# Stage A prologue: first activation block and first down-projection weight loaded, split and multiplied in four k-chunks, rope-key weight loaded and split in four k-chunks, with the first block's latents peeled out of the TensorE loop

A Trainium2 kernel in raw Bass, reviewed for correctness before it was run.

## The reference

~~~python
import numpy as np
import jax
import jax.numpy as jnp
def _softmax(x, axis=-1):
    return jax.nn.softmax(x, axis=axis)
def _gelu(x):
    return jax.nn.gelu(x, approximate=True)
def _silu(x):
    return jax.nn.silu(x)
def _sigmoid(x):
    return jax.nn.sigmoid(x)
def _layernorm(x, axis=-1, eps=1e-05):
    m = jnp.mean(x, axis=axis, keepdims=True)
    v = jnp.var(x, axis=axis, keepdims=True)
    return (x - m) / jnp.sqrt(v + eps)
def _scatter_add(tgt, idx, src, axis=0):
    return tgt.at[idx].add(src)
def _segment_sum(src, seg, n):
    return jax.ops.segment_sum(src, seg, n)
kernel_name = 'mk_seq_postln_d1_jaxref_r8_838479'
def setup_inputs(seed: int=0):
    np.random.seed(seed)
    _w = jnp.asarray
    def _L0_attn_setup():
        import jax, jax.numpy as jnp
        import numpy as np
        HIDDEN = 512
        N_HEADS = 32
        KV_HEADS = 8
        HEAD_DIM = 128
        LOW_RANK = 64
        TOP_K_ROPE = 32
        ROPE_THETA = 10000.0
        B, S = (2, 256)
        GROUPS = N_HEADS // KV_HEADS
        _half = HEAD_DIM // 2
        _m = np.ones(_half, dtype=bool)
        _m[:TOP_K_ROPE] = False
        _m = np.concatenate([_m, _m])
        NOPE_MASK = np.tile(_m, KV_HEADS)
        ROPE_IDX = jnp.asarray(np.where(~NOPE_MASK)[0])
        NOPE_IDX = jnp.asarray(np.where(NOPE_MASK)[0])
        R_DIM = int((~NOPE_MASK).sum())
        C_DIM = LOW_RANK * KV_HEADS
        def _rope_tables(seq_len, dtype):
            inv_freq = 1.0 / ROPE_THETA ** (np.arange(0, HEAD_DIM, 2, dtype=np.float32) / HEAD_DIM)
            pos = np.arange(seq_len, dtype=np.float32)
            freqs = np.outer(pos, inv_freq)
            emb = np.concatenate([freqs, freqs], axis=-1)
            return (jnp.asarray(np.cos(emb), dtype), jnp.asarray(np.sin(emb), dtype))
        def _rotate_half(x):
            x1, x2 = (x[..., :HEAD_DIM // 2], x[..., HEAD_DIM // 2:])
            return jnp.concatenate([-x2, x1], axis=-1)
        key = jax.random.key(seed)
        ks = jax.random.split(key, 7)
        s = 0.02
        return {'hidden_states': jax.random.normal(ks[0], (B, S, HIDDEN), jnp.float32), 'Wq': jax.random.normal(ks[1], (N_HEADS * HEAD_DIM, HIDDEN), jnp.float32) * s, 'Wkr': jax.random.normal(ks[2], (R_DIM, HIDDEN), jnp.float32) * s, 'Wdk': jax.random.normal(ks[3], (C_DIM, HIDDEN), jnp.float32) * s, 'Wupk': jax.random.normal(ks[4], (KV_HEADS * HEAD_DIM - R_DIM, C_DIM), jnp.float32) * s, 'Wupv': jax.random.normal(ks[5], (KV_HEADS * HEAD_DIM, C_DIM), jnp.float32) * s, 'Wo': jax.random.normal(ks[6], (HIDDEN, N_HEADS * HEAD_DIM), jnp.float32) * s}
    _L0_attn_in = _L0_attn_setup()
    def _L0_ffn_setup():
        import jax, jax.numpy as jnp
        import numpy as np
        GROUP = 64
        def dequant_q40(w, s, out_features, in_features):
            msb = w >> 4
            lsb = (w & 15 ^ 8) - 8
            g = jnp.concatenate([msb, lsb], axis=1).reshape(-1, GROUP)
            deq = g.astype(s.dtype) * s[:, None]
            return deq.reshape(out_features, in_features)
        key = jax.random.key(seed)
        ks = jax.random.split(key, 7)
        dim, hidden = (512, 1376)
        B, S = (2, 256)
        def packed(k, din, dout):
            return jax.random.randint(k, (din * dout // GROUP // 2, GROUP), -128, 128, dtype=jnp.int32)
        def scales(k, din, dout):
            return (jax.random.uniform(k, (din * dout // GROUP,), dtype=jnp.float32) + 0.5) * 0.01
        x = jax.random.normal(ks[0], (B, S, dim), dtype=jnp.float32)
        w1 = packed(ks[1], dim, hidden)
        s1 = scales(ks[2], dim, hidden)
        w2 = packed(ks[3], hidden, dim)
        s2 = scales(ks[4], hidden, dim)
        w3 = packed(ks[5], dim, hidden)
        s3 = scales(ks[6], dim, hidden)
        return {'x': x, 'w1': w1, 's1': s1, 'w2': w2, 's2': s2, 'w3': w3, 's3': s3}
    _L0_ffn_in = _L0_ffn_setup()
    _d = {'L0_attn_hidden_states': _L0_attn_in['hidden_states'], 'L0_attn_Wq': _L0_attn_in['Wq'], 'L0_attn_Wkr': _L0_attn_in['Wkr'], 'L0_attn_Wdk': _L0_attn_in['Wdk'], 'L0_attn_Wupk': _L0_attn_in['Wupk'], 'L0_attn_Wupv': _L0_attn_in['Wupv'], 'L0_attn_Wo': _L0_attn_in['Wo'], 'L0_ffn_w1': _L0_ffn_in['w1'], 'L0_ffn_s1': _L0_ffn_in['s1'], 'L0_ffn_w2': _L0_ffn_in['w2'], 'L0_ffn_s2': _L0_ffn_in['s2'], 'L0_ffn_w3': _L0_ffn_in['w3'], 'L0_ffn_s3': _L0_ffn_in['s3']}
    _x0 = _d['L0_attn_hidden_states']
    _d['L0_attn_hidden_states'] = jax.random.normal(jax.random.fold_in(jax.random.key(seed), 1), (2, 1024, 512), dtype=_x0.dtype)
    del _x0
    return _d
def reference(L0_attn_hidden_states, L0_attn_Wq, L0_attn_Wkr, L0_attn_Wdk, L0_attn_Wupk, L0_attn_Wupv, L0_attn_Wo, L0_ffn_w1, L0_ffn_s1, L0_ffn_w2, L0_ffn_s2, L0_ffn_w3, L0_ffn_s3):
    def _L0_attn_ref(hidden_states, Wq, Wkr, Wdk, Wupk, Wupv, Wo):
        import jax, jax.numpy as jnp
        import numpy as np
        HIDDEN = 512
        N_HEADS = 32
        KV_HEADS = 8
        HEAD_DIM = 128
        LOW_RANK = 64
        TOP_K_ROPE = 32
        ROPE_THETA = 10000.0
        B, S = (2, 256)
        GROUPS = N_HEADS // KV_HEADS
        _half = HEAD_DIM // 2
        _m = np.ones(_half, dtype=bool)
        _m[:TOP_K_ROPE] = False
        _m = np.concatenate([_m, _m])
        NOPE_MASK = np.tile(_m, KV_HEADS)
        ROPE_IDX = jnp.asarray(np.where(~NOPE_MASK)[0])
        NOPE_IDX = jnp.asarray(np.where(NOPE_MASK)[0])
        R_DIM = int((~NOPE_MASK).sum())
        C_DIM = LOW_RANK * KV_HEADS
        def _rope_tables(seq_len, dtype):
            inv_freq = 1.0 / ROPE_THETA ** (np.arange(0, HEAD_DIM, 2, dtype=np.float32) / HEAD_DIM)
            pos = np.arange(seq_len, dtype=np.float32)
            freqs = np.outer(pos, inv_freq)
            emb = np.concatenate([freqs, freqs], axis=-1)
            return (jnp.asarray(np.cos(emb), dtype), jnp.asarray(np.sin(emb), dtype))
        def _rotate_half(x):
            x1, x2 = (x[..., :HEAD_DIM // 2], x[..., HEAD_DIM // 2:])
            return jnp.concatenate([-x2, x1], axis=-1)
        bsz, q_len, _ = hidden_states.shape
        dt = hidden_states.dtype
        q = (hidden_states @ Wq.T).reshape(bsz, q_len, N_HEADS, HEAD_DIM).transpose(0, 2, 1, 3)
        k_r0 = hidden_states @ Wkr.T
        key_flat = jnp.zeros((bsz, q_len, KV_HEADS * HEAD_DIM), dt).at[..., ROPE_IDX].set(k_r0)
        k = key_flat.reshape(bsz, q_len, KV_HEADS, HEAD_DIM).transpose(0, 2, 1, 3)
        cos, sin = _rope_tables(q_len, dt)
        cos, sin = (cos[None, None], sin[None, None])
        q = q * cos + _rotate_half(q) * sin
        k = k * cos + _rotate_half(k) * sin
        k_r = k.transpose(0, 2, 1, 3).reshape(bsz, q_len, KV_HEADS * HEAD_DIM)[..., ROPE_IDX]
        c_kv = hidden_states @ Wdk.T
        k_c = c_kv @ Wupk.T
        v = (c_kv @ Wupv.T).reshape(bsz, q_len, KV_HEADS, HEAD_DIM).transpose(0, 2, 1, 3)
        key_full = jnp.zeros((bsz, q_len, KV_HEADS * HEAD_DIM), dt).at[..., NOPE_IDX].set(k_c).at[..., ROPE_IDX].set(k_r)
        k = key_full.reshape(bsz, q_len, KV_HEADS, HEAD_DIM).transpose(0, 2, 1, 3)
        k = jnp.repeat(k, GROUPS, axis=1)
        v = jnp.repeat(v, GROUPS, axis=1)
        scale = 1.0 / jnp.sqrt(jnp.asarray(HEAD_DIM, dt))
        scores = jnp.einsum('bhqd,bhkd->bhqk', q, k) * scale
        causal = jnp.tril(jnp.ones((q_len, q_len), bool))
        scores = jnp.where(causal[None, None], scores, jnp.asarray(-1000000000.0, dt))
        attn = jax.nn.softmax(scores, axis=-1)
        out = jnp.einsum('bhqk,bhkd->bhqd', attn, v)
        out = out.transpose(0, 2, 1, 3).reshape(bsz, q_len, N_HEADS * HEAD_DIM)
        return out @ Wo.T
    def _L0_ffn_ref(x, w1, s1, w2, s2, w3, s3):
        import jax, jax.numpy as jnp
        import numpy as np
        GROUP = 64
        def dequant_q40(w, s, out_features, in_features):
            msb = w >> 4
            lsb = (w & 15 ^ 8) - 8
            g = jnp.concatenate([msb, lsb], axis=1).reshape(-1, GROUP)
            deq = g.astype(s.dtype) * s[:, None]
            return deq.reshape(out_features, in_features)
        dim = x.shape[-1]
        hidden = w1.shape[0] * w1.shape[1] * 2 // dim
        W1 = dequant_q40(w1, s1, hidden, dim)
        W3 = dequant_q40(w3, s3, hidden, dim)
        W2 = dequant_q40(w2, s2, dim, hidden)
        a = jnp.einsum('bsd,hd->bsh', x, W1)
        b = jnp.einsum('bsd,hd->bsh', x, W3)
        h = jax.nn.silu(a) * b
        return jnp.einsum('bsh,dh->bsd', h, W2)
    x = L0_attn_hidden_states
    x = _layernorm(x + _L0_attn_ref(x, L0_attn_Wq, L0_attn_Wkr, L0_attn_Wdk, L0_attn_Wupk, L0_attn_Wupv, L0_attn_Wo), axis=-1)
    x = _layernorm(x + _L0_ffn_ref(x, L0_ffn_w1, L0_ffn_s1, L0_ffn_w2, L0_ffn_s2, L0_ffn_w3, L0_ffn_s3), axis=-1)
    return x
_drawn_inputs = setup_inputs
def setup_inputs(seed=0):
    import zlib
    import numpy as np
    out = dict(_drawn_inputs(seed))
    spreads = {}
    factors = {'L0_attn_Wq': 8.0, 'L0_attn_Wkr': 8.0, 'L0_attn_Wupk': 8.0}
    for name, (base, spread) in spreads.items():
        noise = np.random.default_rng([zlib.crc32(name.encode()), seed]).standard_normal(out[name].shape)
        drawn = base * np.exp(spread * noise) if base else spread * noise
        out[name] = jnp.asarray(drawn.astype(out[name].dtype))
    for name, factor in factors.items():
        out[name] = (out[name] * factor).astype(out[name].dtype)
    return out
~~~

## The kernel before

This version passed the check below.

Parts that the change does not touch are left out, as marked.

~~~python
from contextlib import ExitStack
import numpy as np
import concourse.bass as bass
from concourse import mybir
F32 = mybir.dt.float32
F32R = mybir.dt.float32r
BF16 = mybir.dt.bfloat16
I32 = mybir.dt.int32
ALU = mybir.AluOpType
ACT = mybir.ActivationFunctionType
B, S, D = 2, 1024, 512
HEADS, KV, HD = 32, 8, 128
GQ = HEADS // KV
GROUPS = B * KV
C = 512
F = 1376
P = 128
DC = D // P
TB = 512
NBLK = B * S // TB
QT = S // P
FT = (F + P - 1) // P
HI, LO = 0, 1
PASSES = ((HI, HI), (HI, LO), (LO, HI))
SCALE = float(1.0 / np.sqrt(np.float32(HD)))
MASKED = -1.0e30
EPS = 1e-5
CELLS = QT * GQ
LAG = 3
S_RING = 4
PT_UNITS = 4
UNITS = 12
def pieces(c):
    i = c // GQ
    first = c if i < 4 else 16 + 2 * (c - 16)
    out = [(first, 0, min(4, i + 1))]
    if i >= 4:
        out.append((first + 1, 4, i - 3))
    return out
PIECES = 48
def unit_of(i, j0):
    return i if i < 4 else 4 + 2 * (i - 4) + j0 // 4
UNIT_TILE = [0, 1, 2, 3, 4, 4, 5, 5, 6, 6, 7, 7]
FILL = [('pv', 6, -1, 0), ('wo', 5, -1, 1), ('q1', 0, 0, 2), ('pv', 7, -1, 3), ('wo', 6, -1, 5),
# ... lines 45 to 48 left out
ROOM = [29, 8, 9, 6, 5, 8, 12, 11, 10, 9, 7, 8, 8, 8, 9, 8, 9, 9, 11, 12, 8, 12, 12, 9, 13, 10, 12, 11, 13, 13,
# ... lines 50 to 52 left out
ACT_ORDER = (("take", 0, "q", "normalise", 1, "exp", "weights"),
# ... lines 54 to 56 left out
DVE_ORDER = (("q", "max", "take", 0, 1),
# ... lines 58 to 60 left out
PE_ORDER = (("scores", "fill", "fill", 0, "fill", 1),
# ... lines 62 to 64 left out
SHARES = ((1,), (0, 1), (1, 1.25, 1))
def products(kind, a):
    return 3 * (a + 1) if kind == "pv" else 12
def done_of(done, kind, a):
    return next((s for n, s in done.items() if FILL[n][:2] == (kind, a)), None)
def spread():
    steps, n, at, done = [[] for _ in range(CELLS)], 0, 0, {}
    for s in range(CELLS):
        room = ROOM[s] if s < CELLS - 1 else 10 ** 6
        while n < len(FILL) and FILL[n][3] <= s and room:
            kind, a, _g, _s = FILL[n]
# ... lines 76 to 85 left out
SPREAD = spread()
DONE_AT = {n: s for s in range(CELLS) for n, _a, b in SPREAD[s] if b == products(*FILL[n][:2])}
# ... lines 88 to 113 left out
def bank_before(n, turn):
    shift, bank = 0, n % 2
    while True:
        n -= 1
        if n < 0:
# ... lines 119 to 121 left out
            n, shift = len(FILL) - 1, shift - 1
        if n % 2 == bank and valid(n, turn):
            return FILL[n][0], FILL[n][1], FILL[n][2] + shift
def program(nc, x, xT, wqT, wkrT, wdkT, wupkT, wupvT, woT, w13p, s13p, w2p, s2p, cosT, sinT, shifts, out):
    xs_d = nc.dram_tensor("xs_d", [NBLK, P, 2, DC, TB], F32).ap()
    k_d = nc.dram_tensor("k_d", [GROUPS // 4, 4, P, 2, S], F32).ap()
    v_d = nc.dram_tensor("v_d", [GROUPS, P, QT, 2, HD], F32).ap()
    y_d = nc.dram_tensor("y_d", [B, QT, P, D], F32).ap()
    x1_d = nc.dram_tensor("x1_d", [NBLK, 4, P, D], F32).ap()
    stage_a(nc, x, xT, wkrT, wdkT, wupkT, wupvT, cosT, sinT, xs_d, k_d, v_d, y_d)
    stage_b(nc, wqT, woT, cosT, sinT, xs_d, k_d, v_d, y_d)
    stage_c(nc, w13p, s13p, w2p, s2p, shifts, y_d, x1_d, out)
def words(ap):
    return ap.bitcast(F32)
def three_pass(nc, out, pairs, first=0, end=None):
    every = [(lhsT(a), rhs(b)) for lhsT, rhs in pairs for a, b in PASSES]
    for n in range(first, len(every) if end is None else end):
        ins = nc.tensor.matmul(out, *every[n], start=(n == 0), stop=(n == len(every) - 1))
    return ins
def stage_a(nc, x, xT, wkrT, wdkT, wupkT, wupvT, cosT, sinT, xs_d, k_d, v_d, y_d):
    with ExitStack() as ctx:
        def sb(name, shape, dt):
            return ctx.enter_context(nc.sbuf_tensor(name, shape, dt))
        def sem(name):
            return ctx.enter_context(nc.semaphore(name))
        raw = sb("a_raw", [P, 2, DC, 512], F32)
        wdk = sb("a_wdk", [P, 2, DC, 512], F32R)
        wkr = sb("a_wkr", [P, 2, DC, 512], F32R)
        wupk = sb("a_wupk", [P, 2, DC, 512], F32R)
        wupv = sb("a_wupv", [P, 2, 2, DC, 512], F32R)
        xraw = sb("a_xraw", [P, DC, TB], F32)
        xs = sb("a_xs", [P, 2, 2, DC, TB], F32R)
        cs = sb("a_cs", [P, 2, DC, TB], F32R)
        cosk = sb("a_cos", [P, S], F32)
        sink = sb("a_sin", [P, S], F32)
        rt = sb("a_rt", [P, 4, TB], F32)
        kf = sb("a_kf", [P, 2, TB], F32)
        ks = sb("a_ks", [P, 4, 2, TB], F32R)
        vs = sb("a_vs", [P, 2, 4, 2, HD], F32R)
        nop = sb("a_nop", [P, 2], F32)
        RING = 5
        bank = [ctx.enter_context(nc.psum_tensor(f"a_ps{i}", [P, TB], F32)) for i in range(RING)]
        w_in = [sem("a_w_in0"), sem("a_w_in1")]
        tab_in, x_in = sem("a_tab_in"), sem("a_x_in")
        w_hi, w_lo = sem("a_w_hi"), sem("a_w_lo")
        wdk_lo = sem("a_wdk_lo")
        x_hi, x_lo = sem("a_x_hi"), sem("a_x_lo")
        mm = sem("a_mm")
        bank_free = sem("a_bank_free")
        part_hi = sem("a_part_hi")
        rope_t, rope_done = sem("a_rope_t"), sem("a_rope_done")
        kr_lo = sem("a_kr_lo")
        k_out, xs_out, y_out = sem("a_k_out"), sem("a_xs_out"), sem("a_y_out")
        v_out = [sem("a_v_out0"), sem("a_v_out1")]
        MM0, FREE0, KRLO0, XLO0, OUT0 = 20, RING, 2, 1, 1
        WEIGHTS = [(wdkT, None, wdk), (wkrT, None, wkr), (wupkT, None, wupk), (wupvT, 0, wupv), (wupvT, 1, wupv)]
        NW = len(WEIGHTS)
        CG, RG, NG, VG, GROUPS_A = 0, 4, 8, 12, 20
        def weight_part(n):
            _s, half, w = WEIGHTS[n]
            return (lambda p: w[:, p]) if half is None else (lambda p: w[:, half, p])
        block = ctx.enter_context(nc.Block())
        @block.sync
        def _(sp):
            sp.dma_start(xraw[:], xT[0]).then_inc(x_in, 16)
            for n, (src, half, _w) in enumerate(WEIGHTS):
                if n == 2:
                    sp.wait_ge(wdk_lo, 1)
                if n >= 3:
                    sp.wait_ge(w_lo, n - 2)
                s = src if half is None else src[:, :, half * 512:half * 512 + 512]
                sp.dma_start(raw[:, n % 2], s).then_inc(w_in[n % 2], 16)
                if n == 1:
                    for g in range(4):
                        sp.dma_start(cosk[32 * g:32 * g + 32, :], cosT[0:32, :]).then_inc(tab_in, 16)
                        sp.dma_start(sink[32 * g:32 * g + 32, :], sinT[64:96, :]).then_inc(tab_in, 16)
            def block_of(t, last):
                sp.wait_ge(x_lo, t + 1 + XLO0)
                if not last:
                    sp.dma_start(xraw[:], xT[t + 1]).then_inc(x_in, 16)
                sp.dma_start(xs_d[t], words(xs[:, t % 2])).then_inc(xs_out, 16)
                for n in range(8):
                    quad, part = n // 2 % 2, 2 * (n % 2) + n // 4
                    if n < 4:
                        sp.wait_ge(kr_lo, 4 * t + n + 1 + KRLO0)
                    else:
                        sp.wait_ge(bank_free, GROUPS_A * t + NG + (n - 4) + 1 + FREE0)
                    sp.dma_start(k_d[(t // 2) * 2 + quad, part, :, :, bass.ds((t % 2) * TB, TB)],
                                 words(ks[:, n % 4])).then_inc(k_out, 16)
                for n in range(8):
                    sp.wait_ge(bank_free, GROUPS_A * t + VG + n + 1 + FREE0)
                    sp.dma_start(
                        v_d[bass.ds((t // 2) * KV + 4 * (n % 2), 4), :, (t % 2) * 4 + n // 2]
                        .rearrange("g p l d -> p g (l d)"),
                        words(vs[:, n % 2]).rearrange("p g l d -> p g (l d)")).then_inc(v_out[n % 2], 16)
            with sp.Fori(0, NBLK - 1) as t:
                block_of(t, False)
            sp.dma_start(y_d.rearrange("b i p d -> (b i p) d"), x.rearrange("b s d -> (b s) d")).then_inc(y_out, 16)
            block_of(NBLK - 1, True)
            sp.wait_ge(xs_out, 16 * NBLK + OUT0)
            sp.wait_ge(k_out, 16 * 8 * NBLK + OUT0)
            for p in range(2):
                sp.wait_ge(v_out[p], 16 * 4 * NBLK + OUT0)
            sp.wait_ge(y_out, 16)
        @block.gpsimd
        def _(pool):
            pool.sem_inc(x_lo, XLO0)
            pool.sem_inc(kr_lo, KRLO0)
            for n in range(1, NW):
                pool.wait_ge(w_hi, n + 1)
                w = weight_part(n)
                nc.gpsimd.tensor_tensor(w(LO), raw[:, n % 2], w(HI), ALU.subtract).then_inc(w_lo, 1)
            def rope_lo(t):
                for n in range(4):
                    pool.wait_ge(part_hi, GROUPS_A * t + RG + n + 1)
                    nc.gpsimd.tensor_tensor(ks[:, n, LO], kf[:, n % 2], ks[:, n, HI], ALU.subtract).then_inc(kr_lo, 1)
            with pool.Fori(0, NBLK) as t:
                rope_lo(t)
        @block.scalar
        def _(act):
            act.sem_inc(xs_out, OUT0)
            act.sem_inc(k_out, OUT0)
            act.sem_inc(v_out[0], OUT0)
            act.sem_inc(v_out[1], OUT0)
            def weight_hi(n):
                act.wait_ge(w_in[n % 2], 16 * (n // 2 + 1))
                w = weight_part(n)
                nc.scalar.activation(w(HI), raw[:, n % 2], ACT.Copy).then_inc(w_hi, 1)
            def x_split(t):
                if type(t) is not int:
                    act.wait_ge(xs_out, 16 * (t - 1) + OUT0)
                    nc.scalar.copy(nop[:, 0:1], cosk[:, 0:1])
                    act.wait_ge(x_in, 16 * t + 16)
                    nc.scalar.copy(nop[:, 1:2], cosk[:, 0:1])
                else:
                    act.wait_ge(x_in, 16 * t + 16)
                nc.scalar.activation(xs[:, t % 2, HI], xraw[:], ACT.Copy).then_inc(x_hi, 1)
            def block_of(t, first, last):
                for m in range(DC):
                    act.wait_ge(mm, GROUPS_A * t + CG + m + 1 + MM0)
                    nc.scalar.activation(cs[:, HI, m], bank[(CG + m) % RING][:], ACT.Copy).then_inc(part_hi, 1)
                if first:
                    weight_hi(3)
                    weight_hi(4)
                act.wait_ge(k_out, 16 * 8 * t + OUT0)
                for n in range(4):
                    act.wait_ge(rope_done, 4 * t + n + 1)
                    nc.scalar.activation(ks[:, n, HI], kf[:, n % 2], ACT.Copy).then_inc(part_hi, 1)
                if not last:
                    x_split(t + 1)
                act.wait_ge(k_out, 16 * (8 * t + 4) + OUT0)
                for n in range(4):
                    act.wait_ge(mm, GROUPS_A * t + NG + n + 1 + MM0)
                    nc.scalar.activation(ks[:, n, HI], bank[(NG + n) % RING][:], ACT.Copy).then_inc(part_hi, 1)
                for n in range(8):
                    act.wait_ge(mm, GROUPS_A * t + VG + n + 1 + MM0)
                    act.wait_ge(v_out[n % 2], 16 * (4 * t + n // 2) + OUT0)
                    nc.scalar.activation(vs[:, n % 2, :, HI, :],
                                         bank[(VG + n) % RING][:].rearrange("p (g d) -> p g d", g=4), ACT.Copy).then_inc(part_hi, 1)
            x_split(0)
            for n in range(3):
                weight_hi(n)
            block_of(0, True, False)
            with act.Fori(1, NBLK - 1) as t:
                block_of(t, False, False)
            block_of(NBLK - 1, False, True)
        @block.vector
        def _(dve):
            dve.sem_inc(bank_free, FREE0)
            def x_split(t):
                dve.wait_ge(x_hi, t + 1)
                nc.vector.tensor_tensor(xs[:, t % 2, LO], xraw[:], xs[:, t % 2, HI], ALU.subtract).then_inc(x_lo, 1)
            def block_of(t, last):
                for m in range(DC):
                    dve.wait_ge(part_hi, GROUPS_A * t + CG + m + 1)
                    nc.vector.tensor_tensor(cs[:, LO, m], bank[(CG + m) % RING][:], cs[:, HI, m],
                                            ALU.subtract).then_inc(bank_free, 1)
                dve.wait_ge(tab_in, 16 * 8)
                cos_t, sin_t = (w[:, bass.ds((t % 2) * TB, TB)] for w in (cosk, sink))
                for quad in range(2):
                    if quad == 1:
                        dve.wait_ge(rope_done, 4 * t + 2)
                    for k in range(2):
                        g = RG + 2 * quad + k
                        dve.wait_ge(mm, GROUPS_A * t + g + 1 + MM0)
                        nc.vector.tensor_tensor(rt[:, 2 * k], bank[g % RING][:], cos_t, ALU.mult).then_inc(rope_t, 1)
                        nc.vector.tensor_tensor(rt[:, 2 * k + 1], bank[g % RING][:], sin_t, ALU.mult)\
                            .then_inc(bank_free, 1)
                    dve.wait_ge(rope_t, 4 * t + 2 * quad + 2)
                    dve.wait_ge(bank_free, GROUPS_A * t + RG + 2 * quad + 2 + FREE0)
                    for k, (a, b, op) in enumerate(((0, 3, ALU.subtract), (2, 1, ALU.add))):
                        dve.wait_ge(kr_lo, 4 * t + 2 * quad + k + 1)
                        nc.vector.tensor_tensor(kf[:, k], rt[:, a], rt[:, b], op).then_inc(rope_done, 1)
                if not last:
                    x_split(t + 1)
                for n in range(4):
                    dve.wait_ge(part_hi, GROUPS_A * t + NG + n + 1)
                    nc.vector.tensor_tensor(ks[:, n, LO], bank[(NG + n) % RING][:], ks[:, n, HI],
                                            ALU.subtract).then_inc(bank_free, 1)
                for n in range(8):
                    dve.wait_ge(part_hi, GROUPS_A * t + VG + n + 1)
                    nc.vector.tensor_tensor(vs[:, n % 2, :, LO, :],
                                            bank[(VG + n) % RING][:].rearrange("p (g d) -> p g d", g=4),
                                            vs[:, n % 2, :, HI, :], ALU.subtract).then_inc(bank_free, 1)
            x_split(0)
            dve.wait_ge(w_hi, 1)
            nc.vector.tensor_tensor(wdk[:, LO], raw[:, 0], wdk[:, HI], ALU.subtract).then_inc(wdk_lo, 1)
            with dve.Fori(0, NBLK - 1) as t:
                block_of(t, False)
            block_of(NBLK - 1, True)
        @block.tensor
        def _(pe):
            pe.sem_inc(mm, MM0)
            def group(t, g, pairs):
                pe.wait_ge(bank_free, GROUPS_A * t + g + 1)
                three_pass(nc, bank[g % RING][:], pairs).then_inc(mm, 1)
            def project(w, m, src):
                return [(lambda p, k=k: w(p)[:, k, m * P:(m + 1) * P], lambda p, k=k: src[:, p, k]) for k in range(DC)]
            with pe.Fori(0, NBLK) as t:
                pe.wait_ge(x_lo, t + 1 + XLO0)
                pe.wait_ge(wdk_lo, 1)
                for m in range(4):
                    group(t, CG + m, project(weight_part(0), m, xs[:, t % 2]))
                pe.wait_ge(w_lo, 1)
                for m in range(4):
                    group(t, RG + m, project(weight_part(1), m, xs[:, t % 2]))
                pe.wait_ge(w_lo, 2)
                pe.wait_ge(bank_free, GROUPS_A * t + CG + 4 + FREE0)
                for m in range(4):
                    group(t, NG + m, project(weight_part(2), m, cs))
                pe.wait_ge(w_lo, NW - 1)
                for n in range(8):
                    w, tt = weight_part(3 + n % 2), n // 2
                    group(t, VG + n, [(lambda p, k=k: cs[:, p, k, tt * P:(tt + 1) * P], lambda p, k=k: w(p)[:, k])
                                      for k in range(DC)])
def stage_b(nc, wqT, woT, cosT, sinT, xs_d, k_d, v_d, y_d):
    with ExitStack() as ctx:
        def sb(name, shape, dt):
            return ctx.enter_context(nc.sbuf_tensor(name, shape, dt))
        def sem(name):
            return ctx.enter_context(nc.semaphore(name))
        xs = sb("b_xs", [P, 2, DC, TB], F32R)
        kt = sb("b_kt", [P, 2, S], F32R)
        vt = sb("b_vt", [P, QT, 2, HD], F32R)
        wraw = sb("b_wraw", [P, 2, 512], F32)
        wq = sb("b_wq", [P, GQ, 2, DC, HD], F32R)
        wo = sb("b_wo", [P, GQ, 2, D], F32R)
        qs = sb("b_qs", [P, 2, GQ, 2, TB], F32R)
        sw = sb("b_sw", [P, TB], F32)
        qf = sb("b_qf", [P, TB], F32)
        cosq = sb("b_cos", [P, S], F32)
        sinq = sb("b_sin", [P, S], F32)
        mask = sb("b_mask", [P, S], BF16)
        ident = sb("b_ident", [P, P], F32)
# ... lines 376 to 383 left out
        sps = [ctx.enter_context(nc.psum_tensor(f"b_sps{i}", [P, S], F32)) for i in range(2)]
        tps = [ctx.enter_context(nc.psum_tensor(f"b_tps{i}", [P, 4, P], F32)) for i in range(2)]
        bank = [ctx.enter_context(nc.psum_tensor(f"b_ps{i}", [P, 512], F32)) for i in range(2)]
        tab_in, masked = sem("b_tab_in"), sem("b_masked")
        k_in, v_in, xs_in = sem("b_k_in"), sem("b_v_in"), sem("b_xs_in")
        w_in = [sem("b_w_in0"), sem("b_w_in1")]
        w_hi, w_lo = sem("b_w_hi"), sem("b_w_lo")
        y_in, y_out = [sem("b_y_in0"), sem("b_y_in1")], [sem("b_y_out0"), sem("b_y_out1")]
        s_done = sem("b_s_done")
# ... lines 393 to 403 left out
        LAST = GROUPS - 1
        WPG = 8
        def thru(c):
            return pieces(c)[-1][0] + 1 if c >= 0 else pieces(c + CELLS)[-1][0] + 1 - PIECES
        def cell_at(step, it, turn):
            if step >= 0:
                return (it, step) if turn != "end" and step < CELLS else None
            return (it - 1, step + CELLS) if turn != "first" else None
        def scores_width(i):
            w = P * (i + 1)
            return [(0, max(w, 256))] if w <= 512 else [(0, w // 2), (w // 2, w)]
        def both_banks(ps, i):
            w = P * (i + 1)
            return ps[:, 0:w] if w <= 512 else ps[:, :].rearrange("p (b n) -> p b n", b=2)[:, :, 0:w // 2]
        def like_banks(ap, i):
            return ap if i < 4 else ap.rearrange("p (b n) -> p b n", b=2)
        def steps_of(turn):
            return range(CELLS) if turn != "end" else range(max(DONE_AT[n] for n in DONE_AT if FILL[n][2] < 0) + 3)
        def turns(engine, turn_of):
            turn_of(0, "first")
            with engine.Fori(1, LAST) as it:
                turn_of(it, "loop")
            turn_of(LAST, "last")
            turn_of(GROUPS, "end")
        WO_SPLIT = [DONE_AT[next(n for n, f in enumerate(FILL) if f[:2] == ("wo", 7))] + 1 + h for h in range(GQ)]
        WQ_SPLIT = [max(DONE_AT[n] for n, f in enumerate(FILL) if f[:2] == ("q1", 3)) + 1 + h for h in range(GQ)]
        WO_LOADS = [s - 4 for s in WO_SPLIT]
        WQ_LOADS = [max(WO_SPLIT[2 + h % 2] + 1, s - 4) if h < 2 else WQ_SPLIT[h - 2] + 1
                    for h, s in enumerate(WQ_SPLIT)]
        block = ctx.enter_context(nc.Block())
        @block.sync
        def _(sp):
            def load_wq(it, h):
                sp.wait_ge(w_lo, WPG * it + h + 1)
                sp.dma_start(wraw[:, h % 2].rearrange("p (k m) -> p k m", k=DC), wqT[(it % KV) * GQ + h])\
                    .then_inc(w_in[h % 2], 16)
            def load_wo(it, h):
                sp.wait_ge(w_lo, WPG * it + 4 + h + 1)
                sp.dma_start(wraw[:, h % 2], woT[(it % KV) * GQ + h]).then_inc(w_in[h % 2], 16)
            def load_k(it):
                for part in range(4):
# ... lines 445 to 448 left out
            def load_xs(it, blk):
                sp.dma_start(words(xs[:]), xs_d[(it // KV) * 2 + blk]).then_inc(xs_in, 16)
            def load_y(it, i):
                sp.wait_ge(y_out[i % 2], 16 * (4 * it + i // 2) + YO0)
# ... lines 453 to 456 left out
            def turn_of(it, turn):
                for step in steps_of(turn):
# ... lines 459 to 471 left out
                    for _n, kind, a, g in finished(step, turn, 2):
                        if kind == "wo":
                            store_y(it + g, a)
                            if a + 2 < QT:
                                load_y(it + g, a + 2)
                            elif turn != "end":
                                load_y(it + g + 1, a + 2 - QT)
                    if turn != "end" and step in WO_LOADS:
# ... lines 480 to 483 left out
            for k in range(DC):
                sp.dma_start(words(xs[:, :, k]), xs_d[0, :, :, k]).then_inc(x0_in[k] if k < DC - 1 else xs_in, 16)
            load_wq(0, 1)
            sp.dma_start(sinq[:], sinT).then_inc(tab_in, 16)
            sp.dma_start(cosq[:], cosT).then_inc(tab_in, 16)
            load_wq(0, 2)
            load_wq(0, 3)
# ... lines 491 to 497 left out
            for p in range(2):
                sp.wait_ge(y_out[p], 16 * 4 * GROUPS + YO0)
        @block.gpsimd
        def _(pool):
            pool.sem_inc(w_lo, WL0)
            pool.sem_inc(q_lo, QLO0)
            nc.gpsimd.memset(mask[:], 0.0).then_inc(masked, 1)
            nc.gpsimd.memset(ident[:], 0.0).then_inc(masked, 1)
            pool.wait_ge(masked, 2)
            nc.gpsimd.affine_select(out=mask[:, S - P:S], in_=mask[:, S - P:S], compare_op=ALU.is_ge, fill=MASKED,
                                    base=0, pattern=[[-1, P]], channel_multiplier=1).then_inc(masked, 1)
            nc.gpsimd.affine_select(out=ident[:], in_=ident[:], compare_op=ALU.not_equal, fill=1.0,
                                    base=0, pattern=[[-1, P]], channel_multiplier=1).then_inc(masked, 1)
            def times_sin(it, blk, h):
                pool.wait_ge(sw_done, 2 * (8 * it + 4 * blk + h + 1))
                nc.gpsimd.tensor_tensor(sw[:], sw[:], sinq[:, blk * TB:blk * TB + TB], ALU.mult).then_inc(sin_done, 1)
            def split_q(it, blk, h):
                pool.wait_ge(q_hi, 8 * it + 4 * blk + h + 1)
                nc.gpsimd.tensor_tensor(qs[:, blk, h, LO], qf[:], qs[:, blk, h, HI], ALU.subtract).then_inc(q_lo, 1)
            def split_wq(it, h):
                pool.wait_ge(w_hi, WPG * it + h + 1)
                nc.gpsimd.tensor_tensor(wq[:, h, LO].rearrange("p k m -> p (k m)"), wraw[:, h % 2],
                                        wq[:, h, HI].rearrange("p k m -> p (k m)"), ALU.subtract).then_inc(w_lo, 1)
            def split_wo(it, h):
                pool.wait_ge(w_hi, WPG * it + 4 + h + 1)
                nc.gpsimd.tensor_tensor(wo[:, h, LO], wraw[:, h % 2], wo[:, h, HI], ALU.subtract).then_inc(w_lo, 1)
            def turn_of(it, turn):
                for step in steps_of(turn):
# ... lines 526 to 535 left out
            for h in range(GQ):
                split_wq(0, h)
            pool.wait_ge(tab_in, 32)
            for h in range(GQ):
                times_sin(0, 0, h)
            turns(pool, turn_of)
        @block.scalar
        def _(act):
            act.sem_inc(y_out[0], YO0)
            act.sem_inc(y_out[1], YO0)
            def swap_q(it, blk, h, bk):
                n = 8 * it + 4 * blk + h
                act.wait_ge(q_mm, n + 1)
                act.wait_ge(add_done, n + 1)
                nc.scalar.activation(sw[0:64], bank[bk][64:128], ACT.Copy).then_inc(sw_done, 1)
                nc.scalar.activation(sw[64:128], bank[bk][0:64], ACT.Copy).then_inc(sw_done, 1)
            def hi_q(it, blk, h):
                act.wait_ge(add_done, 8 * it + 4 * blk + h + 1 + ADD0)
                nc.scalar.activation(qs[:, blk, h, HI], qf[:], ACT.Copy).then_inc(q_hi, 1)
            def hi_wq(it, h):
                act.wait_ge(w_in[h % 2], 16 * (4 * it + h // 2 + 1))
                if not (isinstance(it, int) and it == 0):
                    act.wait_ge(q_mm, 8 * it - 4 + h + 1)
                nc.scalar.activation(wq[:, h, HI].rearrange("p k m -> p (k m)"), wraw[:, h % 2], ACT.Copy)\
                    .then_inc(w_hi, 1)
            def hi_wo(it, h):
                act.wait_ge(w_in[h % 2], 16 * (4 * it + 2 + h // 2 + 1))
                act.wait_ge(wo_done, QT * it + WO0)
                nc.scalar.activation(wo[:, h, HI], wraw[:, h % 2], ACT.Copy).then_inc(w_hi, 1)
            def exp(it, c):
                slot, w = c % S_RING, P * (c // GQ + 1)
# ... lines 567 to 585 left out
            def hi_ot(it, i, bk):
                act.wait_ge(pv_done, QT * it + i + 1 + PV0)
                act.wait_ge(wo_done, QT * it + i - 1 + WO0)
                nc.scalar.activation(ot[:, i % 2, HI], bank[bk][:], ACT.Copy).then_inc(ot_hi, 1)
            def take(n, kind, it, a):
                if kind in ("q0", "q1"):
# ... lines 592 to 624 left out
        def _(dve):
            dve.sem_inc(sc_done, SC0)
            dve.sem_inc(pt_lo, PTLO0)
            dve.sem_inc(add_done, ADD0)
            dve.wait_ge(tab_in, 32)
            dve.wait_ge(masked, 4)
            def cos_q(it, blk, h, bk):
# ... lines 632 to 655 left out
            def lo_pt(it, c, which):
                i, h = c // GQ, c % GQ
                for n, j0, nj in pieces(c)[which:which + 1]:
                    u = unit_of(i, j0) % PT_UNITS
                    dve.wait_ge(pt_hi, PIECES * it + n + 1)
                    nc.vector.tensor_tensor(pt[:, u, LO, 0:nj, h * P:(h + 1) * P], tps[n % 2][:, 0:nj],
                                            pt[:, u, HI, 0:nj, h * P:(h + 1) * P], ALU.subtract).then_inc(pt_lo, 1)
            def lo_ot(it, i, bk):
                dve.wait_ge(ot_hi, QT * it + i + 1)
                nc.vector.tensor_tensor(ot[:, i % 2, LO], bank[bk][:], ot[:, i % 2, HI], ALU.subtract)\
                    .then_inc(ot_lo, 1)
            def add_y(it, i, bk):
                dve.wait_ge(wo_done, QT * it + i + 1 + WO0)
                dve.wait_ge(y_in[i % 2], 16 * (4 * it + i // 2 + 1))
                nc.vector.tensor_tensor(ys[:, i % 2], bank[bk][:], ys[:, i % 2], ALU.add).then_inc(y_added, 1)
            def take(n, kind, it, a):
                if kind in ("q0", "q1"):
# ... lines 673 to 699 left out
            for h in range(GQ):
                cos_q(0, 0, h, h % 2)
                add_q(0, 0, h)
                dve.wait_ge(q_hi, h + 1)
                nc.vector.tensor_tensor(qs[:, 0, h, LO], qf[:], qs[:, 0, h, HI], ALU.subtract).then_inc(q_lo, 1)
            turns(dve, turn_of)
        @block.tensor
        def _(pe):
# ... lines 708 to 740 left out
            def queries(it, blk, h, bk, a, b):
                if a == 0:
                    pe.wait_ge(xs_in, 16 * (2 * it + blk + 1))
                    pe.wait_ge(w_lo, WPG * it + h + 1 + WL0)
                ins = head_products(h, bk, a, b)
                if b == products("q0", h):
                    ins.then_inc(q_mm, 1)
            def values(it, i, bk, a, b):
# ... lines 749 to 755 left out
                if b == products("pv", i):
                    ins.then_inc(pv_done, 1)
            def project(it, i, bk, a, b):
                if a == 0:
                    pe.wait_ge(w_lo, WPG * (it + 1) + WL0)
                    pe.wait_ge(ot_lo, QT * it + i + 1)
                ins = three_pass(nc, bank[bk][:],
# ... lines 763 to 766 left out
            FIRST = next(n for n in range(len(FILL)) if valid(n, "first"))
# ... lines 768 to 800 left out
            for k in range(DC - 1):
                pe.wait_ge(x0_in[k], 16)
                if k == 0:
                    pe.wait_ge(w_lo, 1 + WL0)
                head_products(0, 0, 3 * k, 3 * k + 3)
            pe.wait_ge(xs_in, 16)
# ... lines 807 to 812 left out
class LayerNorm:
# ... lines 814 to 820 left out
    def statistics(self, dve, g, tile_in=None):
        nc = self.nc
        for t in range(4):
            if tile_in:
                dve.wait_ge(tile_in[t], 16)
            nc.vector.bn_stats(self.stats[:, t], self.tile(t)).then_inc(self.st, 1)
# ... lines 827 to 837 left out
    def normalise(self, dve, g):
# ... lines 839 to 851 left out
        for t in range(4):
            nc.vector.tensor_scalar(self.tile(t), self.tile(t), self.mv[:, t, 0:1], self.rs[:, t:t + 1],
                                    ALU.subtract, ALU.mult).then_inc(self.done, 1)
def stage_c(nc, w13p, s13p, w2p, s2p, shifts, y_d, x1_d, out):
    with ExitStack() as ctx:
        def sb(name, shape, dt):
            return ctx.enter_context(nc.sbuf_tensor(name, shape, dt))
        def sem(name):
            return ctx.enter_context(nc.semaphore(name))
# ... lines 861 to 872 left out
        ab = [[ctx.enter_context(nc.psum_tensor(f"c_{n}{i}", [P, TB], F32)) for n in "ab"] for i in range(2)]
        yps = [ctx.enter_context(nc.psum_tensor(f"c_y{i}", [P, D], F32)) for i in range(4)]
# ... lines 875 to 887 left out
        LOADS = 5
        TURN = (("t", (0, 1)), ("t", (2,)), ("t", (3,)))
        AHEAD = len(TURN)
# ... lines 891 to 897 left out
        PER = len(items(False))
# ... lines 899 to 910 left out
        def _(sp):
# ... lines 912 to 924 left out
            def weights(f):
                if f >= 2:
                    sp.wait_ge(w_lo, 3 * (f - 1))
                n, b = width(f), f % 2
                at, size = 2 * DC * P * f, 2 * DC * n
# ... lines 930 to 946 left out
            store_x1(1)
            sp.wait_ge(w_lo, 3 * FT)
            load_x1(0)
            def block_io(n, last):
# ... lines 951 to 972 left out
        @block.gpsimd
        def _(pool):
            nc.gpsimd.memset(ident[:], 0.0).then_inc(ids, 1)
            pool.wait_ge(ids, 1)
            nc.gpsimd.affine_select(out=ident[:], in_=ident[:], compare_op=ALU.not_equal, fill=1.0,
                                    base=0, pattern=[[-1, P]], channel_multiplier=1).then_inc(ids, 1)
            for f in range(FT):
                for m in range(3):
                    pool.wait_ge(w_hi, 3 * f + m + 1)
                    lo, src = split_views(m, f, LO)
                    nc.gpsimd.tensor_tensor(lo, src, split_views(m, f, HI)[0], ALU.subtract).then_inc(w_lo, 1)
        @block.scalar
        def _(act):
            def weights_hi(f, ms=(0, 1, 2)):
                for m in ms:
                    act.wait_ge(unpacked, 3 * f + m + 1)
                    hi, src = split_views(m, f, HI)
                    nc.scalar.activation(hi, src, ACT.Copy).then_inc(w_hi, 1)
            def transposed_hi(n, tiles):
                act.wait_ge(t_done, 4 * n + tiles[-1] + 1)
                if type(n) is not int:
                    nc.scalar.copy(nop[:], ident[:, 0:1])
                for j, t in enumerate(tiles):
                    nc.scalar.activation(xs[:, n % 2, HI, :, t * P:(t + 1) * P],
                                         bank_pair(n, tiles)[j][:].rearrange("p (k t) -> p k t", k=DC),
                                         ACT.Copy).then_inc(t_hi, 1)
            def hidden(n, index, f):
                k, w = FT * n + f, width(f)
# ... lines 1001 to 1004 left out
                act.wait_ge(ab_free, before(n, index) + 1)
                nc.scalar.activation(hs[0:w, f % 2, HI], hb[0:w, f % 2], ACT.Copy).then_inc(h_hi, 1)
            def block_of(n, first, last):
                for index, (kind, what) in enumerate(items(last)):
# ... lines 1009 to 1031 left out
        def _(dve):
# ... lines 1033 to 1055 left out
            def transposed_lo(n, tiles):
                for j, t in enumerate(tiles):
                    dve.wait_ge(t_hi, 4 * n + t + 1)
                    nc.vector.tensor_tensor(xs[:, n % 2, LO, :, t * P:(t + 1) * P],
                                            bank_pair(n, tiles)[j][:].rearrange("p (k t) -> p k t", k=DC),
                                            xs[:, n % 2, HI, :, t * P:(t + 1) * P], ALU.subtract)\
                        .then_inc(ab_free if t == tiles[-1] else t_lo, 1)
            def gate(n, index, f):
                k, w = FT * n + f, width(f)
# ... lines 1065 to 1073 left out
            def residual(n):
                dve.wait_ge(x1_in, 16 * n + 16)
                for t in range(4):
# ... lines 1077 to 1080 left out
                    nc.vector.tensor_tensor(norm2.tile(t), yps[t][:], norm2.tile(t), ALU.add).then_inc(z_done, 1)
# ... lines 1082 to 1126 left out
        def _(pe):
# ... lines 1128 to 1135 left out
            def up(n, index, f):
                w = width(f)
                cols = slice(f * P, f * P + w)
                for m, (wt, done) in enumerate(((w1, a_done), (w3, b_done))):
                    pe.wait_ge(w_lo, 3 * f + m + 1)
                    three_pass(nc, ab[index % 2][m][0:w],
                               [(lambda p, k=k: wt[:, p, k, cols], lambda p, k=k: xs[:, n % 2, p, k])
# ... lines 1143 to 1149 left out
            def down(n, f):
                w = width(f)
                pe.wait_ge(w_lo, 3 * f + 3)
                pe.wait_ge(h_lo, FT * n + f + 1 + HLO0)
                if f == 0:
# ... lines 1155 to 1183 left out
def kernel(L0_attn_hidden_states, L0_attn_Wq, L0_attn_Wkr, L0_attn_Wdk, L0_attn_Wupk, L0_attn_Wupv, L0_attn_Wo,
# ... lines 1185 to 1233 left out
    for name, a in arrays.items():
        a = np.ascontiguousarray(a)
        feeds[f"in_{name}"] = a
        args.append(nc.dram_tensor(f"in_{name}", a.shape, mybir.dt.from_np(a.dtype), kind="ExternalInput").ap())
    args.append(nc.dram_tensor("out", (NBLK, 4, P, D), F32, kind="ExternalOutput").ap())
# ... lines 1239 to 1242 left out
~~~

## The change

The change shortens the start of stage A. The first x block and `wdk` arrive as four k-chunks, each on its own semaphore; ScalarE and VectorE split each chunk into HI and LO as it lands, and TensorE accumulates chunk k into four PSUM banks as soon as that chunk is ready. `wkr` is also loaded by chunk, with its LO halves shared between VectorE and GpSimd. Later blocks keep the old scheme, with the counts of `x_in`, `x_hi`, `x_lo`, `w_hi`, `w_lo` and `w_in` moved down to account for the work that left them.

~~~diff
--- before.py
+++ after.py
@@ -163,9 +163,12 @@
         bank = [ctx.enter_context(nc.psum_tensor(f"a_ps{i}", [P, TB], F32)) for i in range(RING)]
         w_in = [sem("a_w_in0"), sem("a_w_in1")]
         tab_in, x_in = sem("a_tab_in"), sem("a_x_in")
         w_hi, w_lo = sem("a_w_hi"), sem("a_w_lo")
-        wdk_lo = sem("a_wdk_lo")
+        first_in = [(sem(f"a_x0_in{k}"), sem(f"a_wdk_in{k}")) for k in range(DC)]
+        first_hi, first_lo = sem("a_first_hi"), sem("a_first_lo")
+        wkr_in = [sem(f"a_wkr_in{k}") for k in range(DC)]
+        wkr_hi, wkr_lo = sem("a_wkr_hi"), [sem("a_wkr_lo0"), sem("a_wkr_lo1")]
         x_hi, x_lo = sem("a_x_hi"), sem("a_x_lo")
         mm = sem("a_mm")
         bank_free = sem("a_bank_free")
         part_hi = sem("a_part_hi")
@@ -182,22 +185,28 @@
             return (lambda p: w[:, p]) if half is None else (lambda p: w[:, half, p])
         block = ctx.enter_context(nc.Block())
         @block.sync
         def _(sp):
-            sp.dma_start(xraw[:], xT[0]).then_inc(x_in, 16)
-            for n, (src, half, _w) in enumerate(WEIGHTS):
+            for k in range(DC):
+                sp.dma_start(xraw[:, k], xT[0, :, k]).then_inc(first_in[k][0], 16)
+                sp.dma_start(raw[:, 0, k], wdkT[:, k]).then_inc(first_in[k][1], 16)
+            for k in range(DC):
+                sp.dma_start(raw[:, 1, k], wkrT[:, k]).then_inc(wkr_in[k], 16)
+            for g in range(4):
+                sp.dma_start(cosk[32 * g:32 * g + 32, :], cosT[0:32, :]).then_inc(tab_in, 16)
+                sp.dma_start(sink[32 * g:32 * g + 32, :], sinT[64:96, :]).then_inc(tab_in, 16)
+            for n, (src, half, _w) in enumerate(WEIGHTS[2:], 2):
                 if n == 2:
-                    sp.wait_ge(wdk_lo, 1)
-                if n >= 3:
-                    sp.wait_ge(w_lo, n - 2)
+                    sp.wait_ge(first_lo, 2 * DC)
+                elif n == 3:
+                    sp.wait_ge(wkr_lo[0], 2)
+                    sp.wait_ge(wkr_lo[1], 2)
+                else:
+                    sp.wait_ge(w_lo, n - 3)
                 s = src if half is None else src[:, :, half * 512:half * 512 + 512]
                 sp.dma_start(raw[:, n % 2], s).then_inc(w_in[n % 2], 16)
-                if n == 1:
-                    for g in range(4):
-                        sp.dma_start(cosk[32 * g:32 * g + 32, :], cosT[0:32, :]).then_inc(tab_in, 16)
-                        sp.dma_start(sink[32 * g:32 * g + 32, :], sinT[64:96, :]).then_inc(tab_in, 16)
             def block_of(t, last):
-                sp.wait_ge(x_lo, t + 1 + XLO0)
+                sp.wait_ge(x_lo, t + XLO0)
                 if not last:
                     sp.dma_start(xraw[:], xT[t + 1]).then_inc(x_in, 16)
                 sp.dma_start(xs_d[t], words(xs[:, t % 2])).then_inc(xs_out, 16)
                 for n in range(8):
@@ -213,8 +222,9 @@
                     sp.dma_start(
                         v_d[bass.ds((t // 2) * KV + 4 * (n % 2), 4), :, (t % 2) * 4 + n // 2]
                         .rearrange("g p l d -> p g (l d)"),
                         words(vs[:, n % 2]).rearrange("p g l d -> p g (l d)")).then_inc(v_out[n % 2], 16)
+            sp.wait_ge(first_lo, 2 * DC)
             with sp.Fori(0, NBLK - 1) as t:
                 block_of(t, False)
             sp.dma_start(y_d.rearrange("b i p d -> (b i p) d"), x.rearrange("b s d -> (b s) d")).then_inc(y_out, 16)
             block_of(NBLK - 1, True)
@@ -226,10 +236,13 @@
         @block.gpsimd
         def _(pool):
             pool.sem_inc(x_lo, XLO0)
             pool.sem_inc(kr_lo, KRLO0)
-            for n in range(1, NW):
-                pool.wait_ge(w_hi, n + 1)
+            for k in (1, 3):
+                pool.wait_ge(wkr_hi, k + 1)
+                nc.gpsimd.tensor_tensor(wkr[:, LO, k], raw[:, 1, k], wkr[:, HI, k], ALU.subtract).then_inc(wkr_lo[1], 1)
+            for n in range(2, NW):
+                pool.wait_ge(w_hi, n - 1)
                 w = weight_part(n)
                 nc.gpsimd.tensor_tensor(w(LO), raw[:, n % 2], w(HI), ALU.subtract).then_inc(w_lo, 1)
             def rope_lo(t):
                 for n in range(4):
@@ -243,20 +256,29 @@
             act.sem_inc(k_out, OUT0)
             act.sem_inc(v_out[0], OUT0)
             act.sem_inc(v_out[1], OUT0)
             def weight_hi(n):
-                act.wait_ge(w_in[n % 2], 16 * (n // 2 + 1))
+                act.wait_ge(w_in[n % 2], 16 * (n // 2))
                 w = weight_part(n)
                 nc.scalar.activation(w(HI), raw[:, n % 2], ACT.Copy).then_inc(w_hi, 1)
             def x_split(t):
                 if type(t) is not int:
                     act.wait_ge(xs_out, 16 * (t - 1) + OUT0)
                     nc.scalar.copy(nop[:, 0:1], cosk[:, 0:1])
-                    act.wait_ge(x_in, 16 * t + 16)
+                    act.wait_ge(x_in, 16 * t)
                     nc.scalar.copy(nop[:, 1:2], cosk[:, 0:1])
                 else:
-                    act.wait_ge(x_in, 16 * t + 16)
+                    act.wait_ge(x_in, 16 * t)
                 nc.scalar.activation(xs[:, t % 2, HI], xraw[:], ACT.Copy).then_inc(x_hi, 1)
+            def first_split():
+                for k in range(DC):
+                    act.wait_ge(first_in[k][0], 16)
+                    nc.scalar.activation(xs[:, 0, HI, k], xraw[:, k], ACT.Copy).then_inc(first_hi, 1)
+                    act.wait_ge(first_in[k][1], 16)
+                    nc.scalar.activation(wdk[:, HI, k], raw[:, 0, k], ACT.Copy).then_inc(first_hi, 1)
+                for k in range(DC):
+                    act.wait_ge(wkr_in[k], 16)
+                    nc.scalar.activation(wkr[:, HI, k], raw[:, 1, k], ACT.Copy).then_inc(wkr_hi, 1)
             def block_of(t, first, last):
                 for m in range(DC):
                     act.wait_ge(mm, GROUPS_A * t + CG + m + 1 + MM0)
                     nc.scalar.activation(cs[:, HI, m], bank[(CG + m) % RING][:], ACT.Copy).then_inc(part_hi, 1)
@@ -277,20 +299,19 @@
                     act.wait_ge(mm, GROUPS_A * t + VG + n + 1 + MM0)
                     act.wait_ge(v_out[n % 2], 16 * (4 * t + n // 2) + OUT0)
                     nc.scalar.activation(vs[:, n % 2, :, HI, :],
                                          bank[(VG + n) % RING][:].rearrange("p (g d) -> p g d", g=4), ACT.Copy).then_inc(part_hi, 1)
-            x_split(0)
-            for n in range(3):
-                weight_hi(n)
+            first_split()
+            weight_hi(2)
             block_of(0, True, False)
             with act.Fori(1, NBLK - 1) as t:
                 block_of(t, False, False)
             block_of(NBLK - 1, False, True)
         @block.vector
         def _(dve):
             dve.sem_inc(bank_free, FREE0)
             def x_split(t):
-                dve.wait_ge(x_hi, t + 1)
+                dve.wait_ge(x_hi, t)
                 nc.vector.tensor_tensor(xs[:, t % 2, LO], xraw[:], xs[:, t % 2, HI], ALU.subtract).then_inc(x_lo, 1)
             def block_of(t, last):
                 for m in range(DC):
                     dve.wait_ge(part_hi, GROUPS_A * t + CG + m + 1)
@@ -322,11 +343,16 @@
                     dve.wait_ge(part_hi, GROUPS_A * t + VG + n + 1)
                     nc.vector.tensor_tensor(vs[:, n % 2, :, LO, :],
                                             bank[(VG + n) % RING][:].rearrange("p (g d) -> p g d", g=4),
                                             vs[:, n % 2, :, HI, :], ALU.subtract).then_inc(bank_free, 1)
-            x_split(0)
-            dve.wait_ge(w_hi, 1)
-            nc.vector.tensor_tensor(wdk[:, LO], raw[:, 0], wdk[:, HI], ALU.subtract).then_inc(wdk_lo, 1)
+            for k in range(DC):
+                dve.wait_ge(first_hi, 2 * k + 1)
+                nc.vector.tensor_tensor(xs[:, 0, LO, k], xraw[:, k], xs[:, 0, HI, k], ALU.subtract).then_inc(first_lo, 1)
+                dve.wait_ge(first_hi, 2 * k + 2)
+                nc.vector.tensor_tensor(wdk[:, LO, k], raw[:, 0, k], wdk[:, HI, k], ALU.subtract).then_inc(first_lo, 1)
+            for k in (0, 2):
+                dve.wait_ge(wkr_hi, k + 1)
+                nc.vector.tensor_tensor(wkr[:, LO, k], raw[:, 1, k], wkr[:, HI, k], ALU.subtract).then_inc(wkr_lo[0], 1)
             with dve.Fori(0, NBLK - 1) as t:
                 block_of(t, False)
             block_of(NBLK - 1, True)
         @block.tensor
@@ -336,25 +362,39 @@
                 pe.wait_ge(bank_free, GROUPS_A * t + g + 1)
                 three_pass(nc, bank[g % RING][:], pairs).then_inc(mm, 1)
             def project(w, m, src):
                 return [(lambda p, k=k: w(p)[:, k, m * P:(m + 1) * P], lambda p, k=k: src[:, p, k]) for k in range(DC)]
-            with pe.Fori(0, NBLK) as t:
-                pe.wait_ge(x_lo, t + 1 + XLO0)
-                pe.wait_ge(wdk_lo, 1)
+            def latents(t):
+                pe.wait_ge(x_lo, t + XLO0)
                 for m in range(4):
                     group(t, CG + m, project(weight_part(0), m, xs[:, t % 2]))
-                pe.wait_ge(w_lo, 1)
+            def first_latents():
+                pairs = [project(weight_part(0), m, xs[:, 0]) for m in range(4)]
+                for k in range(DC):
+                    pe.wait_ge(first_lo, 2 * k + 2)
+                    for m in range(4):
+                        last = three_pass(nc, bank[CG + m][:], pairs[m], 3 * k, 3 * k + 3)
+                        if k == DC - 1:
+                            last.then_inc(mm, 1)
+            def rest(t):
+                pe.wait_ge(wkr_lo[0], 2)
+                pe.wait_ge(wkr_lo[1], 2)
                 for m in range(4):
                     group(t, RG + m, project(weight_part(1), m, xs[:, t % 2]))
-                pe.wait_ge(w_lo, 2)
+                pe.wait_ge(w_lo, 1)
                 pe.wait_ge(bank_free, GROUPS_A * t + CG + 4 + FREE0)
                 for m in range(4):
                     group(t, NG + m, project(weight_part(2), m, cs))
-                pe.wait_ge(w_lo, NW - 1)
+                pe.wait_ge(w_lo, NW - 2)
                 for n in range(8):
                     w, tt = weight_part(3 + n % 2), n // 2
                     group(t, VG + n, [(lambda p, k=k: cs[:, p, k, tt * P:(tt + 1) * P], lambda p, k=k: w(p)[:, k])
                                       for k in range(DC)])
+            first_latents()
+            rest(0)
+            with pe.Fori(1, NBLK) as t:
+                latents(t)
+                rest(t)
 def stage_b(nc, wqT, woT, cosT, sinT, xs_d, k_d, v_d, y_d):
     with ExitStack() as ctx:
         def sb(name, shape, dt):
             return ctx.enter_context(nc.sbuf_tensor(name, shape, dt))
~~~

## The check

The check is the build for the chip, then a run in the instruction-level simulator with its race detector on. The run must end, and the outputs must be finite and agree with the reference within bounds. The ways it can end:

A. it passes
B. a data race: two accesses to the same memory (SBUF, PSUM or DRAM) that nothing orders, a PSUM bank conflict among them
C. a semaphore race: a wait that different increments can meet, or an increment or clear that is not ordered with a wait and can change what the wait sees
D. deadlock or hang: instructions wait on each other for ever, whether the build finds the cycle, the simulator stops, or the run times out
E. NaN or inf turns up in an output or on the way
F. wrong values: finite, but they differ from the reference by more than the check allows
G. a read of memory that was never written or still holds another tile's data, or an access out of bounds
H. the build refuses the kernel: no space, an operand or instruction that the hardware rules do not allow, or a check of the builder such as low-precision accumulation
I. the chip stops the program with an error

## The review, before the run

**First chunks.** Every chunk DMA has its own semaphore, so no partial count can be mistaken for a finished transfer. ScalarE waits 16 on each and increments `first_hi` in the order x0, w0, x1, w1. VectorE waits `2 * k + 1` for x and `2 * k + 2` for wdk, which matches that order. VectorE then raises `first_lo` twice per chunk, and TensorE waits `2 * k + 2`. The HI writes reach TensorE transitively through VectorE.

**Accumulation.** `three_pass(..., 3 * k, 3 * k + 3)` selects exactly the three passes of chunk k, because `every` is ordered by pair and then by pass. `start` falls on n = 0 and `stop` on n = 11. The four open groups use banks 0 to 3, each a full 2 KiB bank. The Trainium skill's PSUM page says a first matmul clears bits only in its own bank, so interleaving these groups is safe. The order of sums per bank is unchanged. `mm` rises by 4 after `MM0`, to 24, as ScalarE's `CG + m + 1 + MM0` expects.

**Banks.** `first_latents` skips `bank_free`, but `FREE0` = 5 already granted groups 0 to 4. Group 4 takes bank 4 with wait 5. Group 5 takes bank 0 with wait 6, which is VectorE's release of group 0.

**`raw` reuse.**
- Slot 0 for `wupk` waits `first_lo >= 8`, so all four wdk subtractions are done, and ScalarE's reads came before them.
- Slot 1 for `wupv` half 0 waits both `wkr_lo` counters at 2. VectorE did k = 0, 2 and GpSimd k = 1, 3. GpSimd's last wait is `wkr_hi >= 4`, so all of ScalarE's reads are covered.
- Slot 0 for half 1 waits `w_lo >= 1`, which is the n = 2 split.

**Weight counts.** `weight_hi(n)` waits `16 * (n // 2)`: 16, 16 and 32 for n = 2, 3, 4. `w_in[0]` receives two DMAs and `w_in[1]` one. The two on `w_in[0]` are never in flight together. GpSimd waits `w_hi >= n - 1`: 1, 2, 3. TensorE waits `w_lo` 1 and then `NW - 2` = 3, the final total.

**x counts.** This shifted family deserves the least trust. `x_lo` starts at 1 and rises once for each of blocks 1 to 3.
- In `block_of(0)` SP's wait is only `x_lo >= 1`, which GpSimd's initial increment meets. What protects `xraw` and `xs[:, 0]` is the added `sp.wait_ge(first_lo, 2 * DC)` ahead of the loop.
- For t = 1, 2, 3 SP waits 2, 3, 4, which is VectorE's `x_split(t)`. TensorE's `latents(t)` waits the same values.
- `x_in` gets 16, 32, 48 and ScalarE waits `16 * t` for t = 1 to 3. `x_hi` runs 1 to 3 against VectorE's wait t.
- VectorE's first `x_lo` increment comes only after SP's t = 0 wait, through the load of `xT[1]`, so the two incrementing engines do not race.
- `xs_out` counts are untouched; rewriting slot 0 for block 2 still waits 17.

**Deadlock.** `first_lo` depends only on the opening loads and ScalarE. `weight_hi(2)` needs SP's load, which needs `first_lo`. GpSimd splits its wkr chunks before waiting on `w_hi`. `weight_hi(3)` and `weight_hi(4)` follow evacuation of the latents, which needs only `first_latents`. The quad 1 rope waits on `kr_lo` need GpSimd after n = 4, and ScalarE has issued that split by then. No cycle appears.

**Other checks.** `xT[0, :, k]` and `wdkT[:, k]` are [P, 512], as are their destinations. No use of `wdk_lo` remains. Stage A holds about 36 semaphores, below the 256 on the core, of which some are reserved. `cosk` and `sink` still have eight DMAs against `16 * 8`. `cs` is rewritten only after `mm` of the next block, which follows the last reads in TensorE order. Products and roundings are the same, so the numerics do not move.

Chances: A 93%, B 2%, C 2%, D 1%, E 0.3%, F 0.7%, G 0.3%, H 0.5%, I 0.2%.

Forecast: A

## The result

The version passed the check. It also gave the right result on a Trainium2 chip.

## Why

The version passed the check and gave the right result on a Trainium2 chip. No run with a line removed is shown, so the slips below are worked out from the code and not run.

**Interleaved accumulation.** TensorE now holds four groups open at once and adds chunk k to each in turn. `three_pass(nc, bank[CG + m][:], pairs[m], 3 * k, 3 * k + 3)` takes entries 3k to 3k+2 of a list ordered by pair and then by pass. Each bank therefore sees the same twelve products in the same order as before. `start` falls only on entry 0 and `stop` only on entry 11. The four outputs are separate tensors of `[P, TB]` fp32, which fill one bank each, so one group's start cannot disturb another.

**Chunk arrival.** Each opening chunk has its own semaphore with a full count of 16. ScalarE alone raises `first_hi`, in the order x0, wdk0, x1, wdk1 and so on. VectorE alone raises `first_lo`, in the same order. The waits `2 * k + 1` and `2 * k + 2` thus name one definite chunk, and TensorE's `pe.wait_ge(first_lo, 2 * k + 2)` covers the HI and LO halves of both operands. Swapping the two ScalarE copies would have let VectorE subtract an operand whose HI half was not yet written.

**Shared split of `wkr`.** VectorE raises `wkr_lo[0]` for chunks 0 and 2, and GpSimd raises `wkr_lo[1]` for chunks 1 and 3. TensorE and the reload of `raw[:, 1]` wait for 2 on both. Waiting on one of them only would have left half of the LO chunks unordered.

**Shifted counts.** `weight_hi(n)` now waits `16 * (n // 2)`, since the first load on each `w_in` semaphore has gone. Suppose the old `n // 2 + 1` had stayed.
- ScalarE would stand in `weight_hi(2)` waiting for 32 on `w_in[0]`.
- Its second increment comes from SP's n = 4 load, which stands behind `sp.wait_ge(w_lo, n - 3)`.
- GpSimd raises `w_lo` only after `pool.wait_ge(w_hi, n - 1)`, and that `w_hi` increment lies behind ScalarE's wait.

That is a closed cycle.

`x_lo` has one step fewer too. GpSimd puts in `XLO0` = 1 and VectorE adds one for each of blocks 1 to 3, which ends at 4. TensorE's `latents(t)` waits 2, 3 and 4. With the old `t + 1 + XLO0`, block 1 would wait for 3. The third count needs `x_split(2)`, which ScalarE and VectorE reach only after block 1's latents, so the kernel would stop there.

**Reuse of `xraw` and `xs[:, 0]`.** SP's `sp.wait_ge(x_lo, t + XLO0)` no longer says anything about block 0, because the initial increment meets it. The order comes from `first_lo >= 2 * DC`, which SP waits for at n = 2 and again ahead of its loop. VectorE's eighth increment follows its last read of `xraw` and its last write of `xs[:, 0, LO]`. It also follows ScalarE's reads and writes, through `first_hi`.

**Reuse of `raw`.** Slot 0 waits for all eight `first_lo` counts before `wupk`, and for the `wupk` split before the last `wupv` half. Slot 1 waits for both `wkr_lo` counters.

The evidence does not settle whether the kernel became faster.

## On a chip

A simulator pass is not yet a chip run; here the chip run also gave the right result. The Trainium skill's page "DMA: Bandwidth & Descriptors" says that only the full count of 16 shows that the data landed, and that transfers in flight on one semaphore can fill each other's count. The code gives each opening x, `wdk` and `wkr` chunk its own semaphore and waits for the whole sum of 128 on `tab_in`.

## The review in hindsight

The forecast was right. What decided it was working the shifted counters through with numbers: `w_in` at 16, 16 and 32, `w_hi` at 1 to 3, `x_lo` at 2 to 4. It also noticed that SP's `x_lo` wait for block 0 is met by the initial increment alone, and then looked for another wait to order the reuse. The remark that VectorE's first `x_lo` increment follows SP's wait closed the semaphore race there.

One attribution is inexact. The review says: "What protects `xraw` and `xs[:, 0]` is the added `sp.wait_ge(first_lo, 2 * DC)` ahead of the loop." The same SP stream already waits for `first_lo` at `2 * DC` when n is 2, before it reaches the loop. By SP's program order that earlier wait already gives the protection, so the one ahead of the loop repeats it. The conclusion does not change.

## What to carry to other kernels

When the first trip is peeled out of a loop, recount every semaphore that the trip used to raise: the totals, each remaining wait, and any initial increment that may now meet a wait by itself. A wait met from the start does not order the buffer's earlier accesses, so find the other line that protects the buffer. When chunks arrive separately, give each DMA in flight its own semaphore or wait for the whole sum, and when two engines share the work on a buffer and neither waits for the other, wait on both of their counters. When open accumulation groups that each begin with a start are interleaved, check that each has its bank, on the quadrants it writes, to itself and that only its first matmul starts it.
